# A change to a kernel

A Trainium2 kernel in raw Bass. Each change is traced through the code before it is run; then its result is given, and at the end why.

## The inputs

From the reference program:

~~~python
kernel_name = 'mk_conv_preact_d2_conv_nhwc768_r2_94e408'
~~~

The reference program's inputs, by name, type and shape:

~~~text
x: float32 [4, 32, 32, 384]
L0_conv_in_proj_w: float32 [384, 384]
L0_conv_conv_w: float32 [192, 1, 3, 3]
L0_conv_conv_b: float32 [192]
L0_conv_x_proj_w: float32 [4, 56, 192]
L0_conv_dt_projs_w: float32 [4, 192, 24]
L0_conv_dt_projs_b: float32 [4, 192]
L0_conv_A_logs: float32 [768, 16]
L0_conv_Ds: float32 [768]
L0_conv_out_norm_g: float32 [192]
L0_conv_out_norm_b: float32 [192]
L0_conv_out_proj_w: float32 [384, 192]
L1_conv_w_qkv: float32 [384, 1152]
L1_conv_b_qkv: float32 [1152]
L1_conv_w_proj: float32 [384, 384]
L1_conv_b_proj: float32 [384]
L1_conv_rel_pos_h: float32 [95, 32]
L1_conv_rel_pos_w: float32 [95, 32]
~~~

## The kernel

This version passes the check below. Parts that the changes do not touch are left out, as marked.

~~~python
import itertools
from contextlib import ExitStack
import concourse.bass as bass
from concourse import mybir
P = 128
B, IMG, C = 4, 32, 384
L = IMG * IMG
CT = C // P
HALF = L // 2
DI, NST, RANK, DIRS = 192, 16, 24, 4
SEQ = DIRS * DI // P
XT = 64
ITEMS = SEQ * NST
PAIR = 2 * NST
NH, HD = 12, 32
HG = P // HD
GROUPS = NH // HG
QB = L // P
STEPS = QB * HG
HEAD_DMAS = 10
HALF_HEAD = HD // 2
REL = 2 * IMG - 1
ATT_SCALE = float(HD) ** -0.5
# ... lines 24 to 41 left out
             ("norm", 1): 10, ("norm", 2): 11, ("split", 0): 81, ("split", 1): 82}
DVE_MID = {("centre", 0): 27, ("centre", 1): 28, ("scale", 0): 34, ("scale", 1): 34.5, ("add", 0): 44, ("add", 1): 45,
           ("add", 2): 46, ("add", 3): 47, ("add", 4): 48, ("add", 5): 49, ("add", 6): 50, ("moments",): 50.5,
           ("var",): 55, ("norm", 0): 60, ("norm", 1): 61, ("norm", 2): 62}
ACT_FRONT = {("rstd",): 8, ("xh",): 16, ("pad",): 40, ("z", 0): 60, ("z", 1): 64.5,
             ("sig", 0, 0): 43, ("sig", 0, 1): 47, ("sig", 0, 2): 49, ("sig", 1, 0): 60.5, ("sig", 1, 1): 63.5,
             ("sig", 1, 2): 65, ("sig", 2, 0): 61, ("sig", 2, 1): 64, ("sig", 2, 2): 65.5, ("sig", 3, 0): 70,
             ("sig", 3, 1): 72, ("sig", 3, 2): 75, ("ucopy", 0): 54, ("ucopy", 1): 59, ("ucopy", 2): 67,
             ("ucopy", 3): 69, ("dts",): 74, ("brows",): 79, ("bchi",): 80}
ACT_MID = {("yf", 0): 11, ("yf", 1): 24, ("sq", 0): 29, ("sq", 1): 30, ("rstd",): 33, ("affine", 0): 37,
           ("affine", 1): 38, ("rstd2",): 56}
POOL_FRONT = {("cap", 0): 45, ("u", 0): 51, ("cap", 1): 62, ("cap", 2): 62.5, ("u", 1): 66.5, ("gate", 0): 68,
              ("cap", 3): 71, ("gate", 1): 77}
POOL_MID = {("gate", 0): 41, ("gate", 1): 42}
for _m, _items in enumerate(TAP_ITEMS):
    for _j, _at in enumerate(_items):
        ACT_FRONT[("tap", _m, _j)] = _at
        if _j:
            POOL_FRONT[("add", _m, _j)] = _at + 2
SP_FRONT = {("next_x",): 72, ("z_store",): 79, ("b_store",): 83, ("bcs",): 87}
SP_MID = {("x_load",): 1, ("z_load",): 2, ("x1_store",): 53, ("xn2_store",): 67}
def due(table, i):
    return sorted((job for job, at in table.items() if i <= at < i + 1), key=table.get)
def in_order(table):
    return sorted(table, key=table.get)
F32 = mybir.dt.float32
BF16 = mybir.dt.bfloat16
U8 = mybir.dt.uint8
ALU = mybir.AluOpType
ACT = mybir.ActivationFunctionType
AX_X = mybir.AxisListType.X
KEPT = {
    "group_mean": (3 * P, C), "ident": (P, P), "to_low": (P, P), "to_high": (P, P), "chan_mean": (P, P),
    "w_out": (2 * P, C),
}
SCAN_MATS = {"w_in": (3 * P, C), "w_xdbl": (3 * P, 2 * P), "w_dt": (P, SEQ * P)}
ATT_MATS = {"w_qkv": (3 * P, 3 * C), "cos": (P, L), "sin": (P, L), "head_rows": (NH, C),
            "rel_h": (P, REL * HG), "rel_w": (P, REL * HG), "w_proj": (3 * P, C)}
COLS = {
    "conv_w": 2 * 9, "conv_b": 2, "dt_b": SEQ, "a_log": SEQ * NST, "skip": 2 * DIRS,
    "norm_g": 2, "norm_b": 2, "b_qkv": 9, "b_proj": 3,
}
class Signal:
    def __init__(self, sem, unit=1):
        self.sem, self.unit = sem, unit
    def after(self, b, n):
        return n * self.unit
    def at(self, n):
        return n * self.unit
def build(nc, x, mats, cols, sel_in, onehot, b_rows, z_rows, x1, xn2, out):
    ctx = ExitStack()
    with ctx:
        def sb(name, shape, dt=F32):
            return ctx.enter_context(nc.sbuf_tensor(name, shape, dt))
        def signal(name, per_image=0, unit=1):
            return Signal(ctx.enter_context(nc.semaphore(name)), unit)
        X = sb("residual", [P, CT, L])
        XN = sb("normed", [P, CT, L])
        W = {}
        for name, (rows, width) in KEPT.items():
            W[name] = sb(name, [min(rows, P), max(rows // P, 1), width])
        COL = {name: sb(name, [P, width]) for name, width in COLS.items()}
        SEL = sb("sel", [3 * 2 * NST, NST, P], BF16)
        one = sb("one", [P, 1])
        eps = sb("eps", [P, 1])
        shift = sb("shift", [P, 1])
        a_neg = sb("a_neg", [P, SEQ * NST])
        a_inf = sb("a_inf", [P, SEQ * NST])
        skip_sum = sb("skip_sum", [P, 2])
        bk_scaled = sb("bk_scaled", [P, GROUPS])
        bn, mv, gs, g_tmp, g_rstd = [[sb(f"{name}_{r}", shape) for r in range(2)] for name, shape in (
            ("bn", [P, CT, 2, 6]), ("mv", [P, CT, 2]), ("gs", [P, CT, 2]), ("g_tmp", [P, CT]), ("g_rstd", [P, CT]))]
        neg_max = sb("neg_max", [P, 4])
        MATS_A, MATS_B = 39 * L, 28 * L
        MASK_AT = MATS_A + sum(max(rows // P, 1) * width for rows, width in SCAN_MATS.values())
        arena = sb("arena", [P, max(MASK_AT + L // 4, 42 * L)])
        PS = ctx.enter_context(nc.psum_tensor("PS", [P, 8 * HALF], F32))
        def banks(k, n=2):
            return PS[:, k * HALF:(k + n) * HALF]
        JOB, C_PSUM, DA, Y_PSUM = banks(0), banks(2), banks(4), banks(6)
        PADDED = JOB
        def place_mats(which, at):
            for name, (rows, width) in which.items():
                k = max(rows // P, 1)
                W[name] = arena[0:min(rows, P), at:at + k * width].rearrange("p (k c) -> p k c", k=k)
                at += k * width
            return at
        place_mats(SCAN_MATS, MATS_A)
        place_mats(ATT_MATS, MATS_B)
        def slots(k, n=1):
# ... lines 132 to 143 left out
        ACC, TMP = slots(28, 2), slots(30, 2)
        XH, EZ = slot(32), slot(38)
        E0, BROWS = XH, XH
        ZS = slots(33, 2)
        XP = slot(35)[:, 0:(IMG // 2 + 2) * IMG]
# ... lines 149 to 153 left out
        def sig_home(which):
            return (E0, E0[:, 0:HALF], EZ, E0[0:XT, :])[which]
# ... lines 156 to 166 left out
        QX = from_mats(19, HG)
        KX = from_mats(23, 2).rearrange("p n l -> p (n l)").rearrange("p (j k) -> p j k", j=HG)
# ... lines 169 to 171 left out
        QKC = from_mats(8, 3)
        RELC = from_mats(30, 2)
# ... lines 174 to 180 left out
        columns = signal("columns_loaded", unit=16)
        first_mats = signal("first_mats", unit=16)
        consts = signal("consts_loaded", unit=16)
        prep = signal("consts_prepared")
        a_exp = ctx.enter_context(nc.semaphore("a_exp"))
        image_done = ctx.enter_context(nc.semaphore("image_done"))
        clearing = ctx.enter_context(nc.semaphore("clearing"))
        image_open = ctx.enter_context(nc.semaphore("image_open"))
        out_stored = ctx.enter_context(nc.semaphore("out_stored"))
        normed_loaded = ctx.enter_context(nc.semaphore("normed_loaded"))
        att_loaded = signal("att_loaded", unit=16)
        onehot_loaded = signal("onehot_loaded", unit=16)
        xn_loaded = signal("xn_loaded", unit=16)
        gn1_stats, gn1_psum, gn1_var, gn1_rstd = [signal(f"gn1_{k}") for k in ("stats", "psum", "var", "rstd")]
        xn_normed = signal("xn_normed")
        xh_psum, xh_saved = signal("xh_psum"), signal("xh_saved")
        pad_psum, xp_saved = signal("pad_psum"), signal("xp_saved")
        pads_zero = signal("pads_zero")
        z_psum, z_saved, z_gated = signal("z_psum"), signal("z_saved"), signal("z_gated")
        z_stored = signal("z_stored", unit=16)
        tap_ready, tap_added = signal("tap_ready"), signal("tap_added")
        sig_exp, sig_capped, sig_ready = signal("sig_exp"), signal("sig_capped"), signal("sig_ready")
        u_gated, u_ready = signal("u_gated"), signal("u_ready")
        dts_psum, dts_saved = signal("dts_psum"), signal("dts_saved")
        bc_psum, b_saved = signal("bc_psum"), signal("b_saved")
        bc_hi, bc_rest, bc_mid, bc_lo = signal("bc_hi"), signal("bc_rest"), signal("bc_mid"), signal("bc_lo")
        bcs_loaded, b_stored = signal("bcs_loaded", unit=16), signal("b_stored", unit=16)
        b_loaded = [signal(f"b_loaded_{r}", unit=16) for r in range(R3)]
        dt_full, dt_free = signal("dt_full"), signal("dt_free")
        c_full = signal("c_full")
        soft_e, soft_ln, soft_q, soft_q2, soft_q3, soft_log = [
            signal(f"soft_{k}") for k in ("e", "ln", "q", "q2", "q3", "log")]
        delta_ready, du_ready = signal("delta_ready"), signal("du_ready")
        da_ready, dbu_ready, scan_done = signal("da_ready"), signal("dbu_ready"), signal("scan_done")
        hc_ready, acc_done, y_saved = signal("hc_ready"), signal("acc_done"), signal("y_saved")
        xr_loaded, z_loaded = signal("xr_loaded", unit=16), signal("z_loaded", unit=16)
        y_psum, yf_saved = signal("y_psum"), signal("yf_saved")
        mean_psum, yc_ready, sq_ready, var_psum = [signal(k) for k in ("mean_psum", "yc_ready", "sq_ready", "var_psum")]
        rstd_ready, ys_ready, ya_ready, yg_ready = [
            signal(k) for k in ("rstd_ready", "ys_ready", "ya_ready", "yg_ready")]
        op_psum, x_added = signal("op_psum"), signal("x_added")
        gn2_stats, gn2_psum, gn2_var, gn2_rstd = [signal(f"gn2_{k}") for k in ("stats", "psum", "var", "rstd")]
        x1_stored, xn2_ready, xn2_stored = signal("x1_stored", unit=16), signal("xn2_ready"), signal("xn2_stored", unit=16)
        dve_a, act_a = signal("dve_a"), signal("act_a")
        x_loaded = signal("x_loaded", unit=16)
        v_psum = signal("v_psum", QB)
        v_saved = signal("v_saved", QB)
        proj_psum = signal("proj_psum", 4 * GROUPS)
        raw_saved = signal("raw_saved", 4 * GROUPS)
        cos_done = signal("cos_done", 4 * GROUPS)
        sin_done = signal("sin_done", 4 * GROUPS)
        rope_ready = signal("rope_ready", 4 * GROUPS)
        rel_psum = signal("rel_psum", 6)
        rel_saved = signal("rel_saved", 6)
        relh_psum = signal("relh_psum", 2 * GROUPS)
        relh_saved = signal("relh_saved", 2 * GROUPS)
        head_loaded = [signal(f"head{j}_loaded", HEAD_DMAS * GROUPS, 16) for j in range(HG)]
        s_psum = signal("s_psum", STEPS * GROUPS)
        max_done = signal("max_done", STEPS * GROUPS)
        exp_done = signal("exp_done", STEPS * GROUPS)
        pt_psum = signal("pt_psum", STEPS * GROUPS)
        pt_saved = [signal(f"pt_saved_{r}", STEPS * GROUPS // 2) for r in range(2)]
        o_psum = signal("o_psum", QB * GROUPS)
        o_saved = signal("o_saved", QB * GROUPS)
        rs_ready = signal("rs_ready", 3)
        rt_psum = signal("rt_psum", 4)
        rt_saved = signal("rt_saved", 4)
        rb_psum = signal("rb_psum", 2 * GROUPS)
        on_ready = signal("on_ready", 2 * GROUPS)
        pj_psum = signal("pj_psum", 2 * CT)
        pj_read = signal("pj_read", 2 * CT)
        dve_step = signal("dve_step")
        def steps(eng, sig):
            count = [0]
            def link(ins):
                count[0] += 1
                ins.then_inc(sig.sem, 1)
                eng.wait_ge(sig.sem, count[0])
            return link
        per_image = range(x_loaded.sem.num, dve_step.sem.num + 1)
        def leave_image(eng, b):
            eng.sem_inc(image_done, 1)
            eng.wait_ge(image_open, b + 1)
        def step_banks(n):
            return banks((0, 4, 2)[n % 3])
        def scores_place(s):
            return step_banks(s if s < 3 else 2 * s - 2)
        def turned_place(s):
            return step_banks(2 * s + 3)
        PREPARED = [(0, "q"), (0, "k"), (1, "q"), (2, "q"), (1, "k"), (2, "k")]
        PLACE = {(0, "q"): 0, (0, "k"): 1, (1, "q"): 0, (2, "q"): 2, (1, "k"): 1, (2, "k"): 1}
        JOBS = [[("proj", n) for n in range(4)] + [("rel", 0), ("rel", 1), ("relh", 0), ("relh", 1)],
                [("proj", n) for n in range(4, 10)] + [("rel", n) for n in range(2, 6)]
                + [("relh", n) for n in range(2, 6)],
                [("proj", 10), ("proj", 11)]]
        START = [(m, ()) for m in range(4)] + [(None, (0, 1)), (4, (2, 3)), (5, (4, 5)), (6, ()), (7, ()),
                                               (None, (6, 7))]
        JOB_AT = [{k: m for m, k in enumerate([2, 4, 6, 8, 10, 12, 16, 18, 20, 22, 24, 25, 26, 27])}, {6: 0, 10: 1}, {}]
        ROPE_FOR, REL_FOR = [4, 10, 12], [2, 6, 6]
        def job_bank(phase, m):
            return 7 if phase else 4 + m % 4
        def last_use(n):
            return n - 4 if n < 6 else n - 2
# ... lines 284 to 289 stand in the diff
            return slice(h * HALF, (h + 1) * HALF)
        N_COLUMNS = len(COLS) + 1
        LATER = [name for name in KEPT if name != "group_mean"]
        N_CONST, PREPARED_BY = len(LATER) + 1, 5
        block = ctx.enter_context(nc.Block())
        @block.sync
        def _(sp):
            def load_mats(which, sig):
                for name in which:
                    rows = which[name][0]
                    at = W[name][:, :, :] if name in KEPT else W[name]
                    sp.dma_start(at, mats[name].rearrange("(k p) c -> p k c", k=max(rows // P, 1))
                                 ).then_inc(sig.sem, 16)
            def load_image(dst, src, i, sem):
                sp.dma_start(dst, src[i:i + 1, :, :].rearrange("o (k p) l -> p (o k) l", p=P)).then_inc(sem, 16)
            def front(f, what):
                if what == "next_x":
                    sp.wait_ge(z_psum.sem, z_psum.at(2 * f + 2))
                    if f + 1 < B:
                        load_image(XN[:, :, :], x, f + 1, xn_loaded.sem)
                    else:
                        sp.wait_ge(xn2_stored.sem, xn2_stored.at(1))
                        load_image(XN[:, :, :], xn2, 0, normed_loaded)
                elif what == "z_store":
                    sp.wait_ge(z_gated.sem, z_gated.at(2 * f + 2))
                    sp.dma_start(z_rows[f, 0:P, :], ZS[:, 0, :]).then_inc(z_stored.sem, 16)
                    sp.dma_start(z_rows[f, P:DI, :], ZS[0:XT, 1, :]).then_inc(z_stored.sem, 16)
                elif what == "b_store":
                    sp.wait_ge(b_saved.sem, b_saved.at(f + 1))
                    for g in range(2):
                        sp.dma_start(b_rows[f, 32 * g:32 * g + 32, :], BROWS[64 * g:64 * g + 32, :]
                                     ).then_inc(b_stored.sem, 16)
                else:
                    for part, ready in enumerate((bc_hi, bc_mid, bc_lo)):
                        sp.wait_ge(ready.sem, ready.at(f + 1))
                        for g in range(2):
                            sp.dma_start(BCS[f % 2][32 * part:32 * part + 32, g, :],
                                         BCP[64 * g + 32:64 * g + 64, part, :]).then_inc(bcs_loaded.sem, 16)
            def mid(m, what):
                if what == "x_load":
# ... lines 330 to 332 left out
                elif what == "z_load":
                    if m + 2 <= B:
                        sp.wait_ge(z_stored.sem, z_stored.at(2 * min(m + 2, B)))
                    for j, rows in ((0, slice(0, P)), (1, slice(P, DI))):
# ... lines 337 to 354 left out
                    row = 32 * (t // 3) + NST * order + n
                    sp.dma_start(BSB[rows, i % R3, :],
                                 b_rows[b, row:row + 1, :].to_broadcast([rows.stop - rows.start, L])
                                 ).then_inc(b_loaded[i % R3].sem, 16)
            load_image(XN[:, :, :], x, 0, xn_loaded.sem)
            for name in COLS:
                sp.dma_start(COL[name][:, :], cols[name]).then_inc(columns.sem, 16)
            load_mats({"group_mean": KEPT["group_mean"]}, columns)
            load_mats(SCAN_MATS, first_mats)
            load_mats({name: KEPT[name] for name in LATER}, consts)
            sp.dma_start(SEL[:, :, :], sel_in).then_inc(consts.sem, 16)
            for what, in in_order(SP_FRONT):
                front(0, what)
            for b in range(B):
                for i in range(ITEMS):
                    if b + 1 < B:
                        for what, in due(SP_FRONT, i):
                            front(b + 1, what)
                    if b:
                        for what, in due(SP_MID, i):
                            mid(b - 1, what)
                    load_b(b, i)
                    if b + 1 == B and i == 70:
                        sp.wait_ge(op_psum.sem, op_psum.at(2 * CT * (B - 1)))
                        load_mats(ATT_MATS, att_loaded)
            mid(B - 1, "x_load")
            sp.wait_ge(dbu_ready.sem, dbu_ready.at(ITEMS * B))
            mid(B - 1, "z_load")
            sp.wait_ge(acc_done.sem, acc_done.at(ITEMS * B))
            for j in range(HG):
                for h in range(2):
                    sp.dma_start(KX[64 * h + HD:64 * h + 2 * HD, j, :], onehot[:, h * HALF:(h + 1) * HALF]
                                 ).then_inc(onehot_loaded.sem, 16)
            mid(B - 1, "x1_store")
            mid(B - 1, "xn2_store")
            sp.wait_ge(x1_stored.sem, x1_stored.at(B))
            sp.wait_ge(xn2_stored.sem, xn2_stored.at(B))
            sp.sem_inc(out_stored, 2 * 16)
            with sp.Fori(0, B) as b:
# ... lines 394 to 418 stand in the diff
                sp.dma_start(XN[:, :, :], xn2[bass.ds((b + 1) % B, 1), :, :].rearrange("o (k p) l -> p (o k) l", p=P)
                             ).then_inc(normed_loaded, 16)
                for h in range(2):
                    sp.wait_ge(pj_read.sem, pj_read.after(b, CT * (h + 1)))
                    at = slice(h * HALF, (h + 1) * HALF)
                    sp.dma_start(out[bass.ds(b, 1), :, at].rearrange("o (k p) l -> p (o k) l", p=P), OUT[:, :, at]
                                 ).then_inc(out_stored, 16)
                sp.wait_ge(image_done, 4 * b + 4)
                sp.sem_inc(clearing, 1)
                sp.sem_clear(per_image)
                sp.sem_inc(image_open, 1)
            sp.wait_ge(out_stored, 2 * 16 * (B + 1))
            sp.wait_ge(normed_loaded, 16 * (B + 1))
        @block.tensor
        def _(pe):
            def half_product(dst, h, pairs):
                for k, (lhs, rhs) in enumerate(pairs):
                    last = pe.matmul(dst, lhs, rhs(h), start=(k == 0), stop=(k == len(pairs) - 1))
                return last
            def product(dst, pairs):
                for h in range(2):
                    for k, (lhs, rhs) in enumerate(pairs):
                        last = pe.matmul(dst[:, half(h)], lhs, rhs(h), start=(k == 0), stop=(k == len(pairs) - 1))
                return last
            def flat(ap):
                return lambda h: ap[:, h * HALF:(h + 1) * HALF]
            def add_halves(dst, lhs, rhs, start, stop):
                for h in range(2):
                    last = pe.matmul(dst[:, half(h)], lhs, rhs[:, half(h)], start=start, stop=stop,
                                     skip_group_check=True)
                return last
            def group_stats(r):
                for m in range(CT):
                    near = [k for k in range(CT) if abs(k - m) <= 1]
                    for k in near:
                        last = pe.matmul(JOB[:, 2 * m:2 * m + 2], W["group_mean"][:, k, m * P:(m + 1) * P],
                                         mv[r][:, k, :], start=(k == near[0]), stop=(k == near[-1]),
                                         skip_group_check=True)
                return last
            xn = [flat(XN[:, k, :]) for k in range(CT)]
            low, high, idn, cm = [W[name][:, 0, :] for name in ("to_low", "to_high", "ident", "chan_mean")]
            def front(f, what, *args):
# ... lines 461 to 474 left out
                elif what == "pad":
# ... lines 476 to 480 left out
                    for part, row, first_row, n_rows in ((0, 1, 0, 15), (1, 0, 15, 16), (0, 16, 15, 2), (1, 16, 31, 1)):
                        last = pe.matmul(PADDED[XT * part:XT * part + XT, row * IMG:(row + n_rows) * IMG],
# ... lines 483 to 486 left out
                elif what == "z":
# ... lines 488 to 496 left out
                    c0, rows = ((DI, P), (DI + P, XT))[part]
# ... lines 498 to 513 left out
            def mid(m, what, *args):
# ... lines 515 to 517 left out
                if what == "y":
# ... lines 519 to 529 left out
                    else:
                        last = add_halves(JOB[0:XT, :], (idn, low)[k][:, 0:XT], YSB[:, k + 1, :], k == 0, k == 1)
                    if k == 2 - j:
                        last.then_inc(y_psum.sem, 1)
                elif what == "mean":
# ... lines 535 to 538 left out
                    else:
                        last = add_halves(JOB, cm[0:XT, :], yf(m, 1)[0:XT, :], False, True)
                        last.then_inc(mean_psum.sem, 1)
                elif what == "var":
# ... lines 543 to 546 left out
                    else:
                        last = add_halves(JOB, cm[0:XT, :], sq(m, 1)[0:XT, :], False, True)
                        last.then_inc(var_psum.sem, 1)
                elif what == "out":
# ... lines 551 to 558 left out
                    half_product(banks(k % 2, 1), h, [
                        (W["w_out"][:, 0, c * P:(c + 1) * P], flat(yf(m, 0))),
                        (W["w_out"][0:XT, 1, c * P:(c + 1) * P], flat(yf(m, 1)[0:XT, :]))]).then_inc(op_psum.sem, 1)
# ... lines 562 to 588 left out
            def c_product(b, i):
# ... lines 590 to 597 left out
                if len(parts) == 1:
                    first = parts[0][1] * XT
# ... lines 600 to 642 left out
            with pe.Fori(0, B) as b:
# ... lines 644 to 651 left out
                job_saved = {"proj": raw_saved, "rel": rel_saved, "relh": relh_saved}
                def job(phase, m, blocks=()):
# ... lines 654 to 659 left out
                    dst = banks(job_bank(phase, m), 1)
                    if kind == "proj":
# ... lines 662 to 664 left out
                        half_product(dst, h, [(W["w_qkv"][:, k, c0:c0 + P], xn[k]) for k in range(CT)]
                                     ).then_inc(proj_psum.sem, 1)
                    elif kind == "relh":
                        g, h = divmod(n, 2)
                        pe.wait_ge(rope_ready.sem, rope_ready.after(b, (2, 6, 8)[g]))
                        for r in range(IMG // 2):
                            at = h * IMG // 2 + r
                            t, row = divmod(r, HG)
                            last = pe.matmul(dst[IMG * row:IMG * row + IMG, t * P:(t + 1) * P],
                                             QKC[:, PLACE[g, "q"], at * IMG:(at + 1) * IMG],
# ... lines 675 to 677 left out
                    else:
                        pe.wait_ge(rope_ready.sem, rope_ready.after(b, 2 if n < 2 else 8))
                        part, groups, lines = (n, 1, IMG // 2) if n < 2 else (n - 2, 2, IMG // 4)
                        grid = QKC[:, 0:2 * groups - 1:2, :].rearrange("p g (h w) -> p g h w", h=IMG)
                        for r in range(lines):
                            at = part * lines + r
                            last = pe.matmul(dst[:, r * groups * IMG:(r + 1) * groups * IMG],
# ... lines 685 to 693 left out
                def scores(s):
                    g, k = divmod(s, STEPS)
                    qb, j = divmod(k, HG)
                    if qb == 0:
                        pe.wait_ge(head_loaded[j].sem, head_loaded[j].after(b, HEAD_DMAS * (g + 1)))
                    if s == 1:
                        pe.wait_ge(rel_saved.sem, rel_saved.after(b, 2))
# ... lines 701 to 704 left out
                    for h in range(2):
                        rows = slice(2 * HD * h, 2 * HD * h + 2 * HD)
                        last = pe.matmul(scores_place(s)[:, h * HALF:(h + 1) * HALF],
                                         QX[rows, j, qb * P:(qb + 1) * P], KX[rows, j, :], start=True, stop=True)
                    last.then_inc(s_psum.sem, 1)
                def turn_probs(s):
                    pe.wait_ge(exp_done.sem, exp_done.after(b, s + 1))
                    if s + 1 < STEPS * GROUPS:
# ... lines 713 to 718 left out
                def weigh(n, part, parts=2):
# ... lines 720 to 725 left out
                    for t in range(part * QB // parts, (part + 1) * QB // parts):
                        for j in range(HG):
                            head = HG * g + j
                            last = pe.matmul(banks(6, 1)[HD * j:HD * j + HD, (n % 2) * P:(n % 2 + 1) * P],
                                             V[:, t, head * HD:(head + 1) * HD], PT[:, n % 2, j, t, :],
# ... lines 731 to 733 left out
                def late(job):
                    if job[0] == "sums":
                        k, h = divmod(job[1], 2)
                        heads = slice(0, 2 * HG) if k == 0 else slice(2 * HG, 3 * HG)
                        pe.wait_ge(rs_ready.sem, rs_ready.after(b, 1 if k == 0 else h + 2))
                        if job[1] == 0:
                            pe.wait_ge(raw_saved.sem, raw_saved.after(b, 4 * GROUPS))
# ... lines 741 to 769 left out
                for m, blocks in START:
                    if m is None:
# ... lines 772 to 779 left out
                for s in range(STEPS * GROUPS):
                    g, k = divmod(s, STEPS)
                    if s + 2 < STEPS * GROUPS:
# ... lines 783 to 785 left out
                    if g + 1 == GROUPS and k in LATE_AT:
# ... lines 787 to 789 left out
                    if s + 1 == STEPS * GROUPS:
# ... lines 791 to 795 left out
                wait_turned_saved(STEPS * GROUPS - 2)
                project(2, (0, 1))
                late(("norm", 2, 1))
                weigh(QB * GROUPS - 1, 0, 1)
                pe.wait_ge(on_ready.sem, on_ready.after(b, 2 * GROUPS))
# ... lines 801 to 804 left out
        def _(dve):
# ... lines 806 to 817 left out
            def stats(r, src, k, h):
                return dve.bn_stats(bn[r][:, k, h, :], src[:, k, half(h)])
# ... lines 820 to 830 left out
            def normalise(r, src, k):
                return dve.tensor_scalar(src[:, k, :], src[:, k, :], gs[r][:, k, 0:1], g_rstd[r][:, k:k + 1],
# ... lines 833 to 863 left out
            def mid(m, what, *args):
                if what == "centre":
                    j, = args
                    rows = slice(0, (P, XT)[j])
# ... lines 868 to 871 left out
                elif what == "scale":
                    j, = args
                    rows = slice(0, (P, XT)[j])
# ... lines 875 to 878 left out
                elif what == "add":
# ... lines 880 to 882 left out
                    if k < 2 * CT:
                        h, c = divmod(k, CT)
                        dve.wait_ge(op_psum.sem, op_psum.at(2 * CT * m + k + 1))
                        dve.tensor_tensor(X[:, c, half(h)], X[:, c, half(h)], banks(k % 2, 1), ALU.add
# ... lines 887 to 959 left out
            with dve.Fori(0, B) as b:
                link = steps(dve, dve_step)
                def job(phase, m):
                    kind, n = JOBS[phase][m]
                    src = banks(job_bank(phase, m), 1)
                    if kind == "proj":
                        h, raw = n % 2, RAW[n if n < 4 else n % 2]
                        dve.wait_ge(raw_saved.sem, raw_saved.after(b, n + 1))
                        if n >= 2:
                            dve.wait_ge(rope_ready.sem, rope_ready.after(b, n - 1))
                        dve.tensor_tensor(RT2[0:XT, h, :], raw[XT:P, :], W["sin"][XT:P, 0, half(h)], ALU.mult)
                        dve.tensor_tensor(RT2[XT:P, h, :], raw[0:XT, :], W["sin"][0:XT, 0, half(h)], ALU.mult
                                          ).then_inc(sin_done.sem, 1)
                    elif kind == "rel":
# ... lines 974 to 976 left out
                        if n == 2:
                            for loaded in head_loaded:
                                dve.wait_ge(loaded.sem, loaded.after(b, HEAD_DMAS))
                        part, groups, lines = (n, 1, IMG // 2) if n < 2 else (n - 2, 2, IMG // 4)
                        at = slice(part * lines, (part + 1) * lines)
                        dst = RELC[:, 0:groups, :].rearrange("p g (h w) -> p g h w", h=IMG)[:, :, :, at]
                        src = src.rearrange("p (w g h) -> p g h w", g=groups, h=IMG)
                        for g in range(groups):
                            last = dve.tensor_copy(dst[:, g], src[:, g])
                        last.then_inc(rel_saved.sem, 1)
                    elif kind == "relh":
                        g, h = divmod(n, 2)
                        dve.wait_ge(relh_psum.sem, relh_psum.after(b, n + 1))
                        dve.tensor_copy(RELH[g][:, half(h)].rearrange("p (t j k) -> p t j k", j=HG, k=IMG),
                                        src.rearrange("p (t k j) -> p t j k", j=HG, k=IMG)
# ... lines 992 to 999 left out
                def late(job):
                    if job[0] == "sums":
# ... lines 1002 to 1004 left out
                        if job[1] == 0:
                            for loaded in head_loaded:
                                dve.wait_ge(loaded.sem, loaded.after(b, HEAD_DMAS * GROUPS))
                        dve.tensor_copy(RT[0:rows, half(h)], banks(7, 1)[0:rows, :]).then_inc(rt_saved.sem, 1)
                    elif job[0] == "norm":
# ... lines 1010 to 1012 left out
                        link(dve.tensor_tensor(OT[:, g, half(h)], OT[:, g, half(h)], banks(7, 1), ALU.mult))
                        dve.tensor_scalar(OT[:, g, half(h)], OT[:, g, half(h)], COL["b_qkv"][:, 6 + g:7 + g], None,
                                          ALU.add).then_inc(on_ready.sem, 1)
                    else:
# ... lines 1017 to 1020 left out
                        dve.scalar_tensor_tensor(out=OUT[:, m, half(h)], in0=banks(7 if h == 0 else m, 1),
                                                 scalar=COL["b_proj"][:, m:m + 1], in1=X[:, m, half(h)],
                                                 op0=ALU.add, op1=ALU.add).then_inc(pj_read.sem, 1)
                def invert_sums(which):
                    last_step = (2 * STEPS, 2 * STEPS + STEPS // 2, 3 * STEPS)[which]
# ... lines 1026 to 1029 left out
                def biased_scores(s):
                    g, k = divmod(s, STEPS)
                    qb, j = divmod(k, HG)
                    dve.wait_ge(s_psum.sem, s_psum.after(b, s + 1))
# ... lines 1034 to 1046 left out
                for s in range(STEPS * GROUPS):
                    g, k = divmod(s, STEPS)
# ... lines 1049 to 1054 left out
                    if g + 1 == GROUPS and k - 2 in LATE_AT:
                        late(LATE_AT[k - 2])
                    if g + 1 == GROUPS:
                        if k == 2:
                            invert_sums(0)
                        elif k == STEPS // 2 + 2:
                            invert_sums(1)
                save_turned(STEPS * GROUPS - 2)
# ... lines 1063 to 1067 left out
        def _(act):
# ... lines 1069 to 1083 left out
            def tap(f, m, j):
                n = TAPS[j]
                w = COL["conv_w"][:, 9 * m + n:9 * m + n + 1]
                src = (XH, XP)[m].rearrange("p (h w) -> p h w", w=IMG)
                rows = (IMG, IMG // 2)[m]
                if j == 0:
                    ready = (xh_saved, xp_saved)[m]
                    act.wait_ge(ready.sem, ready.at(f + 1))
# ... lines 1092 to 1095 left out
                    act.activation(acc, src[:, m:m + rows, :], ACT.Identity, bias=COL["conv_b"][:, m:m + 1], scale=w
                                   ).then_inc(tap_ready.sem, 1)
                    return
                dst, dy, dx = tap_region(f, m, j)
# ... lines 1100 to 1104 left out
                act.activation(dst[:, y0:y1, x0:x1], src[:, y0 + dy + m:y1 + dy + m, x0 + dx:x1 + dx], ACT.Copy, scale=w
                               ).then_inc(tap_ready.sem, 1)
            def sigmoid(f, which, q):
                src, dst = (ACC[:, 0, :], ACC[:, 1, 0:HALF], ZS[:, 0, :], ZS[0:XT, 1, :])[which], sig_home(which)
                if q == 0:
# ... lines 1110 to 1117 left out
                    act.activation(dst, src, ACT.Exp, scale=-1.0).then_inc(sig_exp.sem, 1)
                elif q == 1:
                    act.wait_ge(sig_capped.sem, sig_capped.at(4 * f + which + 1))
                    link(act.activation(dst, dst, ACT.Ln, bias=one[0:dst.shape[0], 0:1]))
                else:
                    act.activation(dst, dst, ACT.Exp, scale=-1.0).then_inc(sig_ready.sem, 1)
            def copy_u(f, k):
                act.wait_ge(u_gated.sem, u_gated.at(2 * f + 1 + k // 2))
                u1, u2 = u_tile(f, 1), u_tile(f, 2)
                if k == 0:
                    if f:
                        act.wait_ge(du_ready.sem, du_ready.at(SEQ * (f - 1) + 4))
                    act.activation(grid(u1[XT:P, :]), by_column(U01[0:XT, 0, :]), ACT.Copy)
                elif k == 1:
                    act.activation(grid(u2[0:XT, :]), by_column(U01[XT:P, 0, :]), ACT.Copy)
                else:
                    for h in range(2):
                        src = ACC[XT * h:XT * h + XT, 1, 0:HALF]
                        if k == 2:
                            act.activation(u1[0:XT, half(h)], src, ACT.Copy)
                        else:
                            last = act.activation(grid(u2[XT:P, :])[:, :, h * (IMG // 2):(h + 1) * (IMG // 2)],
                                                  by_column(src), ACT.Copy)
                    if k == 3:
                        last.then_inc(u_ready.sem, 1)
            def front(f, what, *args):
# ... lines 1144 to 1151 left out
                elif what == "pad":
# ... lines 1153 to 1155 left out
                    act.activation(XP[0:XT, IMG:(last_row + 1) * IMG], PADDED[0:XT, IMG:(last_row + 1) * IMG], ACT.Copy)
                    act.activation(XP[XT:P, 0:last_row * IMG], PADDED[XT:P, 0:last_row * IMG], ACT.Copy
                                   ).then_inc(xp_saved.sem, 1)
                elif what == "z":
# ... lines 1160 to 1165 left out
                    rows = (P, XT)[part]
# ... lines 1167 to 1184 left out
            def mid(m, what, *args):
                rows = slice(0, (P, XT)[args[0]]) if args else None
# ... lines 1187 to 1239 left out
            def save_sums_of_pair(pair):
                act.wait_ge(acc_done.sem, acc_done.at(PAIR * (pair + 1)))
                j = pair % 3
                straight, turned = (slice(0, (P, XT, 0)[j]), slice((P, XT, 0)[j], P))
# ... lines 1244 to 1274 left out
            with act.Fori(0, B) as b:
# ... lines 1276 to 1302 left out
                for m, blocks in START:
                    if m is not None:
# ... lines 1305 to 1307 left out
                for s in range(STEPS * GROUPS):
                    g, k = divmod(s, STEPS)
# ... lines 1310 to 1320 left out
                save_turned(STEPS * GROUPS - 3)
                save_sums(QB * GROUPS - 2)
                save_turned(STEPS * GROUPS - 1)
                save_sums(QB * GROUPS - 1)
                leave_image(act, b)
        @block.gpsimd
        def _(pool):
            def front(f, what, *args):
                if what == "add":
                    m, j = args
                    rows = (IMG, IMG // 2)[m]
                    src, dy, dx = tap_region(f, m, j)
# ... lines 1333 to 1339 left out
                    pool.tensor_tensor(acc, acc, src[:, y0:y1, x0:x1], ALU.add).then_inc(tap_added.sem, 1)
# ... lines 1341 to 1353 left out
                else:
                    part, = args
                    rows = (P, XT)[part]
# ... lines 1357 to 1359 left out
            def mid(m, what, *args):
                j, = args
                rows = (P, XT)[j]
# ... lines 1363 to 1366 left out
                                   ).then_inc(yg_ready.sem, 1)
            def delta(tile):
                pool.wait_ge(soft_log.sem, soft_log.at(tile + 1))
                pool.tensor_tensor(DELTA[:, tile % 2, :], DELTA[:, tile % 2, :], SR, ALU.add
                                   ).then_inc(delta_ready.sem, 1)
            def times_u(tile):
                b, s = divmod(tile, SEQ)
                pool.wait_ge(u_ready.sem, u_ready.at(b + 1))
                pool.wait_ge(delta_ready.sem, delta_ready.at(tile + 1))
                pool.tensor_tensor(DU[:, tile % 2, :], DELTA[:, tile % 2, :], u_tile(b, TILE_ORDER[s] % 3), ALU.mult
                                   ).then_inc(du_ready.sem, 1)
            def times_b(at):
                tile, n = divmod(at, NST)
                if n == 0:
                    pool.wait_ge(du_ready.sem, du_ready.at(tile + 1))
                pool.wait_ge(b_loaded[at % R3].sem, b_loaded[at % R3].at(b_count(at)))
                if at >= R3:
                    pool.wait_ge(scan_done.sem, scan_done.at(at - R3 + 1))
                pool.tensor_tensor(DBU[:, at % R3, :], DU[:, tile % 2, :], BSB[:, at % R3, :], ALU.mult
                                   ).then_inc(dbu_ready.sem, 1)
            for job in in_order(POOL_FRONT):
                front(0, *job)
            delta(0)
            times_u(0)
            for b in range(B):
                for i in range(ITEMS):
                    n, tile = i % NST, (ITEMS * b + i) // NST + 1
                    times_b(ITEMS * b + i)
                    if n == DELTA_AT and tile < SEQ * B:
                        delta(tile)
                    if n == DU_AT and tile < SEQ * B:
                        times_u(tile)
                    if b + 1 < B:
                        for job in due(POOL_FRONT, i):
                            front(b + 1, *job)
                    if b:
                        for job in due(POOL_MID, i):
                            mid(b - 1, *job)
            for job in in_order(POOL_MID):
# ... lines 1406 to 1411 stand in the diff
                    pool.wait_ge(raw_saved.sem, raw_saved.after(b, n + 1))
                    pool.tensor_tensor(RT1[:, h, :], RAW[n if n < 4 else n % 2], W["cos"][:, 0, at], ALU.mult
                                       ).then_inc(cos_done.sem, 1)
                    pool.wait_ge(cos_done.sem, cos_done.after(b, n + 1))
                    pool.wait_ge(sin_done.sem, sin_done.after(b, n + 1))
                    if n in (4, 10):
                        for loaded in head_loaded:
# ... lines 1419 to 1424 stand in the diff
        return [(slice(0, XT), 0), (slice(XT, P), 1)]
    return [(slice(0, P), 0 if t % 3 == 0 else 1)]
def b_count(at):
    return sum(len(b_parts(TILE_ORDER[k // NST % SEQ])) for k in range(at % R3, at + 1, R3))
def kernel(x, L0_conv_in_proj_w, L0_conv_conv_w, L0_conv_conv_b, L0_conv_x_proj_w, L0_conv_dt_projs_w,
           L0_conv_dt_projs_b, L0_conv_A_logs, L0_conv_Ds, L0_conv_out_norm_g, L0_conv_out_norm_b,
           L0_conv_out_proj_w, L1_conv_w_qkv, L1_conv_b_qkv, L1_conv_w_proj, L1_conv_b_proj,
           L1_conv_rel_pos_h, L1_conv_rel_pos_w):
    import ml_dtypes
    import numpy as np
    import concourse.bacc as bacc
    from concourse.bass_utils import run_bass_kernel_spmd
    f = np.float32
    def halves(v, twice=False):
        v = np.asarray(v)
        o = np.zeros((P, 2) + v.shape[1:], f)
        o[:, 0] = v[:P]
        o[:XT, 1] = v[P:]
        if twice:
            o[XT:, 1] = v[P:]
        return o
    def tiles(v):
        return np.ascontiguousarray(np.asarray(v).reshape(-1, P).T)
    mats, cols = {}, {}
    mats["w_in"] = np.asarray(L0_conv_in_proj_w).T
    xp = np.asarray(L0_conv_x_proj_w)
    w = np.zeros((2, DI, 2 * P), f)
    for k in range(DIRS):
        order = k % 2
        w[order, :, 32 * k:32 * k + RANK] = xp[k, :RANK].T
        for c in range(2):
            at = P + 64 * (k // 2) + 32 * c + NST * (k % 2)
            w[order, :, at:at + NST] = xp[k, RANK + NST * c:RANK + NST * (c + 1)].T
    mats["w_xdbl"] = np.concatenate([w[0], w[1]])
    wd = np.zeros((P, DIRS * DI), f)
    for k in range(DIRS):
        wd[32 * k:32 * k + RANK, DI * k:DI * (k + 1)] = np.asarray(L0_conv_dt_projs_w)[k].T
    mats["w_dt"] = wd
    wo = np.zeros((2 * P, C), f)
# ... lines 1464 to 1466 left out
    paired = HD * (pos % XT // HALF_HEAD) + 2 * (pos % HALF_HEAD) + pos // XT
    qkv_order = np.arange(3 * C)
    for k in range(2 * GROUPS):
# ... lines 1470 to 1474 left out
    freqs = (1.0 / np.power(f(10000.0), np.arange(0, HD, 4, dtype=f) / f(HD))).astype(f)
    tok = np.arange(L)
    ang = np.concatenate([(tok % IMG).astype(f)[:, None] * freqs, (tok // IMG).astype(f)[:, None] * freqs], 1)
    mats["cos"] = np.cos(ang).T[pos % HALF_HEAD]
    mats["sin"] = np.sin(ang).T[pos % HALF_HEAD] * np.where(pos < XT, 1, -1)[:, None]
    mats["ident"] = np.eye(P)
    mats["to_low"] = np.eye(P, k=-XT)
    mats["to_high"] = np.eye(P, k=XT)
    mats["chan_mean"] = np.full((P, P), 1.0 / DI)
    hr = np.zeros((NH, C), f)
    hr[ch // HD, ch] = 1.0
    mats["head_rows"] = hr
    for name, table in (("rel_h", L1_conv_rel_pos_h), ("rel_w", L1_conv_rel_pos_w)):
        rel = np.zeros((HG, HD, REL, HG), f)
# ... lines 1489 to 1500 left out
    sel = np.zeros((3, 2, NST, NST, 2, XT), f)
# ... lines 1502 to 1526 left out
~~~

## The check

Each version is built for the chip and then run in the instruction-level simulator with its race detector on. The run must end, and the outputs must be finite and agree with the reference within bounds. A version can fail by a data race, a semaphore race, a deadlock, NaN or inf, wrong values, a read of memory that it has not written, or a refusal by the build. The simulator fills memory that was never written with NaN and refuses most reads of bytes that still belong to an earlier tile. The race detector takes semaphore waits and drains, with what follows from them, as order. Queue order serves between TensorE's matmuls and transposes, except in the row-tile case below; on another engine it does not order a compute instruction's write after an earlier compute instruction's read, whatever the distance. It also counts as data races, when nothing orders them, two engines on one PSUM bank and 32-partition quadrant, reads included; two matmuls from different row tiles of one tiling mode into one bank and quadrant; and two Pool instructions in which different Q7 cores both read or both write the same 16 partitions, the cores being counted from each operand's start partition. A wait on an engine's compute instruction covers its earlier compute instructions. Most reads of SBUF or PSUM bytes last written under another tensor's name are refused, padding included.

## Change 1, to the kernel above

~~~diff
--- before.py
+++ after.py
@@ -284,6 +284,17 @@
         LATE = [("sums", 0), ("norm", 0, 0), ("norm", 1, 0), ("sums", 1), ("norm", 0, 1), ("norm", 1, 1),
                 None, None, None, ("sums", 2), ("norm", 2, 0), ("proj", 0, 0), ("proj", 1, 0), ("proj", 2, 0)]
         LATE_AT = {2 * m + 2: job for m, job in enumerate(LATE) if job}
+        def operands(g, j):
+            copies = [[], [], [(QX[2 * HD * h + HD:2 * HD * h + 2 * HD, j, :], RELC[j::HG, g // 2, :])
+                               for h in range(2)]]
+            for h in range(2):
+                for odd in range(2):
+                    at = XT * odd + HALF_HEAD * j
+                    rows = slice(2 * HD * h + HALF_HEAD * odd, 2 * HD * h + HALF_HEAD * (odd + 1))
+                    copies[0].append((QX[rows, j, :], QKC[at:at + HALF_HEAD, PLACE[g, "q"], :]))
+                    copies[1].append((KX[rows, j, :], QKC[at:at + HALF_HEAD, PLACE[g, "k"], half(h)]))
+            return copies
+        OWN_HEADS = {"sp": range(HG // 2), "pool": range(HG // 2, HG)}
         def norm_count(g, h):
             return 2 * h + g + 1 if g < 2 else 5 + h
         def half(h):
@@ -394,25 +405,15 @@
                 sp.wait_ge(out_stored, 2 * 16 * (b + 1))
                 sp.dma_start(X[:, :, :], x1[bass.ds(b, 1), :, :].rearrange("o (k p) l -> p (o k) l", p=P)
                              ).then_inc(x_loaded.sem, 16)
-                def operands(g, j):
-                    copies = [[], [], [(QX[2 * HD * h + HD:2 * HD * h + 2 * HD, j, :], RELC[j::HG, g // 2, :])
-                                       for h in range(2)]]
-                    for h in range(2):
-                        for odd in range(2):
-                            at = XT * odd + HALF_HEAD * j
-                            rows = slice(2 * HD * h + HALF_HEAD * odd, 2 * HD * h + HALF_HEAD * (odd + 1))
-                            copies[0].append((QX[rows, j, :], QKC[at:at + HALF_HEAD, PLACE[g, "q"], :]))
-                            copies[1].append((KX[rows, j, :], QKC[at:at + HALF_HEAD, PLACE[g, "k"], half(h)]))
-                    return copies
                 for k, (ready, count) in enumerate(((rope_ready, 2), (rope_ready, 4), (rel_saved, 2))):
                     sp.wait_ge(ready.sem, ready.after(b, count))
-                    for j in range(HG):
+                    for j in OWN_HEADS["sp"]:
                         for dst, src in operands(0, j)[k]:
                             sp.dma_start(dst, src).then_inc(head_loaded[j].sem, 16)
                 for g in range(1, GROUPS):
                     sp.wait_ge(rope_ready.sem, rope_ready.after(b, ROPE_FOR[g]))
                     sp.wait_ge(rel_saved.sem, rel_saved.after(b, REL_FOR[g]))
-                    for j in range(HG):
+                    for j in OWN_HEADS["sp"]:
                         sp.wait_ge(s_psum.sem, s_psum.after(b, STEPS * g - HG + j + 1))
                         for dst, src in itertools.chain(*operands(g, j)):
                             sp.dma_start(dst, src).then_inc(head_loaded[j].sem, 16)
@@ -1406,6 +1407,19 @@
                 mid(B - 1, *job)
             pool.wait_ge(att_loaded.sem, att_loaded.at(len(ATT_MATS)))
             with pool.Fori(0, B) as b:
+                def load_first(k):
+                    ready, count = ((rope_ready, 2), (rope_ready, 4), (rel_saved, 2))[k]
+                    pool.wait_ge(ready.sem, ready.after(b, count))
+                    for j in OWN_HEADS["pool"]:
+                        for dst, src in operands(0, j)[k]:
+                            pool.dma_start(dst, src).then_inc(head_loaded[j].sem, 16)
+                def load_group(g):
+                    pool.wait_ge(rope_ready.sem, rope_ready.after(b, ROPE_FOR[g]))
+                    pool.wait_ge(rel_saved.sem, rel_saved.after(b, REL_FOR[g]))
+                    for j in OWN_HEADS["pool"]:
+                        pool.wait_ge(s_psum.sem, s_psum.after(b, STEPS * g - HG + j + 1))
+                        for dst, src in itertools.chain(*operands(g, j)):
+                            pool.dma_start(dst, src).then_inc(head_loaded[j].sem, 16)
                 for n in range(2 * len(PREPARED)):
                     tensor, h = divmod(n, 2)
                     at = slice(h * HALF, (h + 1) * HALF)
@@ -1419,6 +1433,12 @@
                             pool.wait_ge(loaded.sem, loaded.after(b, HEAD_DMAS * (1 if n == 4 else 2)))
                     pool.tensor_tensor(QKC[:, PLACE[PREPARED[tensor]], at], RT1[:, h, :], RT2[:, h, :], ALU.add
                                        ).then_inc(rope_ready.sem, 1)
+                    if n in (1, 3):
+                        load_first(n // 2)
+                    if n == 3:
+                        load_first(2)
+                    if n in (9, 11):
+                        load_group(1 if n == 9 else 2)
                 leave_image(pool, b)
 def b_parts(t):
     if t % 3 == 1:
~~~

### Trace

1. Hunks in order.
 - Hunk 1 moves `operands(g, j)` up into `build` and adds `OWN_HEADS`: sp gets heads 0 and 1, pool gets heads 2 and 3. It touches QX, KX, QKC, RELC.
 - Hunk 2 drops the local `operands` on sp and narrows both sp loops to `OWN_HEADS["sp"]`. It touches `head_loaded[0..1]`.
 - Hunk 3 adds `load_first(k)` and `load_group(g)` on the Pool engine. They wait on rope_ready, rel_saved and s_psum, and increment `head_loaded[2..3]`.
 - Hunk 4 calls them after rotations n = 1, 3, 9 and 11.

2. Names. `operands` uses `half`, PLACE, QX, KX, QKC and RELC. `def half(h)` stands a few lines below in `build` and is called only later, inside the engine blocks, so the closure resolves. `b` in the helpers is the Pool `Fori` variable. `ROPE_FOR` and `REL_FOR` are in `build`. This closes.

3. Count of copies. For one (g, j): `copies[0]` has 4 entries, `copies[1]` 4, `copies[2]` 2, total 10 = HEAD_DMAS. HG = 128 // 32 = 4, so `range(2)` and `range(2, 4)` cover every head once. Each semaphore reaches 160, 320 and 480 over three groups, as before. Every increment of one head semaphore comes from one issuing engine.

4. Legality. The sources and destinations are SBUF. The old copies ran from sp, and the Trainium skill ties casting DMAs to GpSimd, so no restriction is added for these plain copies. `RELC[j::HG, g // 2, :]` steps dim 0 only. The longest copy is 32 partitions by 1024 columns, a few dozen runs, and no transpose is asked for. Nothing here makes Pool illegal as issuer.

5. Software descriptors need the 16 KiB SBUF carveout. Does the kernel leave it? X and XN take 24576 bytes, the KEPT matrices 4608 + 4·512 + 3072 = 9728, COLS 584, SEL 4096, a_neg and a_inf 768. The arena is max(39936 + 2688 + 256, 43008) = 43008 words, 172032 bytes. These make 211784. The pairs bn, mv, gs, g_tmp, g_rstd take 2·(144 + 24 + 24 + 12 + 12) = 432, and one, eps, shift, skip_sum, bk_scaled, neg_max 48. The total is 212264, below about 208 KiB. The change allocates nothing, and the carveout fits beside it.

6. First trip on Pool, group 0. n = 0 and 1 write QKC slot 0 (`PLACE[0,"q"]`), rope_ready 1 and 2. `load_first(0)` waits rope_ready 2, which is Pool's own completion, and then reads slot 0. n = 2 and 3 write slot 1; `load_first(1)` waits 4. So the DMA reads of QKC follow the writes by a wait, not by queue order.

7. `load_first(2)` waits rel_saved 2 before n = 4. Is this a cycle? PE rel 0 and 1 wait rope_ready 2. DVE in phase 0 runs proj 0 to 3; proj 3 waits rope_ready 2, and then come rel 0 and 1. The `if n == 2` wait on head_loaded belongs to rel 2. Nothing printed on the way to rel_saved 2 needs rope_ready 5. In addition, the old Pool at n = 4 waited for all ten copies of each head, which themselves needed rel_saved 2. No cycle arises.

8. Overwrites. n = 4 and 5 write slot 0 for (1, "q"); before the add Pool waits every head at 10 DMAs, including its own. n = 8 and 9 write slot 1 under the same wait. n = 6 and 7 use slot 2. At n = 10, slot 1 is rewritten for (2, "k") after a wait for 20 DMAs. DVE rel 2 rewrites RELC only after all heads reach 10. Group 2 reads RELC[:, 1], and no rel job writes those bytes again until the next image. Each reader is covered.

9. Middle trip: `load_group(1)` after n = 9 waits rope_ready 10, rel_saved 6 and then s_psum 32 − 4 + j + 1, that is 31 and 32. Head j's last scores in group 0 are step 28 + j, so QX and KX rows are free.
 Deadlock question: Pool now computes the cosine product of n = 10 after s_psum 32. Does group 0 need it? `JOB_AT[0]` ends phase 1, with proj 9 at k = 12, the last rel at k = 22 and relh up to k = 27; relh waits at most rope_ready 6 there, rel 8. Proj 10 is phase 2, m = 0, at k = 6 of group 1. So steps 0 to 31 need nothing from n = 10.

10. Last trip: `load_group(2)` after n = 11 waits rope_ready 12, rel_saved 6, s_psum 63 and 64. Proj 11 is at k = 10 of group 1, and group 1 steps need only head_loaded at 20, which step 9 issued. Pool has no rotation left afterwards, only `leave_image`. It does not hold anyone.

11. Semaphore race on intermediate values. Could group 1 increments of head 2 meet a wait for 10? PE passes its wait for 10 before issuing step 2, and s_psum 31 follows it. DVE's wait for 10 precedes rel_saved 3, and the load waits rel_saved 6. Pool's own wait at n = 4 precedes. For 20, Pool's wait at n = 10 precedes `load_group(2)`, and PE's wait at group 1 precedes s_psum 63. Each wait has one set of increments.

12. Clearing. sp clears `per_image` after image_done 4·b + 4. PE waits all heads at 30 before group 2 scores, so every Pool DMA has landed before PE leaves. Pool leaves only after its waits. The next image's waits come after `image_open`.

13. First image: sp waited acc_done and other signals before its loop, and Pool did not. Are QX and KX free of the scan phase? Pool reaches its first copy after raw_saved and sin_done; by those, ACT, DVE and, through proj_psum, PE are past their scan work. DMA loads of that phase (BSB, BCS, gate rows) were consumed by engines that waited on them, and the stores of z and b rows precede the matching loads. The onehot copies fill KX rows 32..63 and 96..127, while head copies fill 0..31 and 64..95, which are disjoint.

14. Later images: sp's copies followed `sp.wait_ge(out_stored, 2 * 16 * (b + 1))`, and Pool has no such wait of its own before its copies. This matters only if OUT shares bytes with QX or KX of heads 2 and 3. The placement of OUT is left out. The printed wait stands directly before the load of X, and DVE writes OUT with X as `in1`; nothing printed puts OUT on QX. The question stays open as a residual risk.

15. Weighing. Counts, reads of QKC and RELC, reuse of QX and KX, semaphore thresholds and progress all close on printed lines. The riskiest new access is the Pool DMA into QX and KX for groups 1 and 2, closed by `pool.wait_ge(s_psum.sem, s_psum.after(b, STEPS * g - HG + j + 1))`. The open point is the lost out_stored order, which would be a data race if OUT overlapped QX. The forecast is that the version passes.

Verdict before the run: it passes the check (chance of passing: 75 in 100).

### Result

The version deadlocked.

~~~text
DeadlockException: Deadlock detected!
simulate(): machine quiescent with 23 timeline(s) still parked — deadlock:
  core 0 I-10173: parked on SemWait { wait: SyncWait { sync_type: semaphore, id: 203, ant_name: Some("s_psum"), wait_mode: sem_ge_imm, wait_value: Some(3), wait_reg: None }, receive_overhead_ns: 7 }
  core 0 I-1133: parked on SemWait { wait: SyncWait { sync_type: semaphore, id: 194, ant_name: Some("rope_ready"), wait_mode: sem_ge_imm, wait_value: Some(10), wait_reg: None }, receive_overhead_ns: 0 }
  core 0 I-12356: parked on SemWait { wait: SyncWait { sync_type: semaphore, id: 204, ant_name: Some("max_done"), wait_mode: sem_ge_imm, wait_value: Some(3), wait_reg: None }, receive_overhead_ns: 8 }
  core 0 I-14368: parked on Pool's wait for descriptor-ring space: semaphore 201 is at 64 and must reach 1024, the software DGE's count for a DMA issued earlier. If it was cleared without a dma_reset, or decremented other than by inc_swdge_sem(mode="sub"), Pool hangs here on hardware too.
[cut]
~~~

## Trying a fix

The Pool line says that semaphore 201 stands at 64 and must reach 1024. The message names 203 as `s_psum`; counting back through the declarations makes 201 `head_loaded[2]`, which change 1 moved to `pool.dma_start(dst, src)`. An image adds 3·10·16 = 480 to it. Two images and the four copies of `load_first(0)` give 960 + 64 = 1024, so this is the third image. `sp.sem_clear(per_image)` zeroed the semaphore twice, while the software DGE's count ran on. Step 12 judged the clear only by landed data. Heads 2 and 3 need semaphores that are never cleared, with waits that count on over the images, as `out_stored` has. Redefining `after` for the list reaches every waiter; `head_loaded` moves as one list. The message is cut after this line.

~~~diff
--- before.py
+++ after.py
@@ -223,4 +223,7 @@
         x1_stored, xn2_ready, xn2_stored = signal("x1_stored", unit=16), signal("xn2_ready"), signal("xn2_stored", unit=16)
         dve_a, act_a = signal("dve_a"), signal("act_a")
+        head_loaded = [signal(f"head{j}_loaded", unit=16) for j in range(HG)]
+        for loaded in head_loaded:
+            loaded.after = lambda b, n: 16 * HEAD_DMAS * GROUPS * b + 16 * n
         x_loaded = signal("x_loaded", unit=16)
         v_psum = signal("v_psum", QB)
@@ -235,5 +238,4 @@
         relh_psum = signal("relh_psum", 2 * GROUPS)
         relh_saved = signal("relh_saved", 2 * GROUPS)
-        head_loaded = [signal(f"head{j}_loaded", HEAD_DMAS * GROUPS, 16) for j in range(HG)]
         s_psum = signal("s_psum", STEPS * GROUPS)
         max_done = signal("max_done", STEPS * GROUPS)
~~~

Declared before `x_loaded`, the four semaphores fall outside `per_image`, so they agree with the software DGE's count and end at 4·480 = 1920. Waits become 480·b + 16·n, in the same form as `4 * b + 4`. Next-image increments still follow `image_open`. The risks are a left-out use with another `b`, the added register expressions, and a race in later images that the deadlock hid. These weigh less than the exact match of 1024. Chance of passing: 83 in 100.

The patched version passed the check.

The run confirms that the deadlock is gone in the simulator; it was not run on a chip. The patch cures the fault and adds no order between copies. It moves more than needed: the forecast's "the four semaphores" agreeing with the software DGE's count holds for heads 2 and 3 alone, since sp issues heads 0 and 1. "Reaches every waiter" guesses at left-out lines. Step 12 also weighed `image_open`, not "only" landed data. That heads 2 and 3 "need semaphores that are never cleared" was too strong: the message faults a clear without a `dma_reset`, and a clear with one was not tried.

## Why change 1 failed

The deciding rule comes from the message: Pool's software DGE keeps its own count for a completion semaphore, and a clear without `dma_reset` does not reset that count. Here Pool needed ring space and waited for 1024, which the twice cleared semaphore, at 64 in an image that adds at most 480, could not reach. Before the change sp issued these copies; by the Trainium skill's DMA page, their descriptors came from hardware. The message says that Pool hangs on hardware too.

The trace in hindsight. Step 12 went wrong. It reached `per_image` and asked whether every Pool DMA had landed and whether waits followed `image_open`. It assumed that a semaphore with no copy in flight may be cleared, whoever issued the copies.

Step 5 came near: it named the software descriptors' carveout, but treated it as space and never asked how ring entries are reclaimed. Step 3 counted the increments of one image and did not carry them across the clear. Steps 6 to 11 traced waits within one image, so a failure in the third was out of view, and the progress claims of steps 7, 9 and 10 left out Pool's own wait for ring space. Step 4's "Nothing here makes Pool illegal as issuer" holds for the copies themselves, which Pool still issues in the patched version; the step did not weigh the clear of their completion semaphore. Step 9 has a false count: relh 4 and 5 also run in phase 1, with g = 2, and by `(2, 6, 8)[g]` they wait for rope_ready 8, not at most 6. Its conclusion does not turn on this, since rope_ready 8 comes from n = 7. Step 15 was false where it said that semaphore thresholds and progress all close.

The printed code had the makings: `per_image = range(x_loaded.sem.num, dve_step.sem.num + 1)` includes `head_loaded`, and the change puts `pool.dma_start` on it. The ring rule itself is not in the code.

The open question of step 14 stands unchanged in the patched version, which met no race there in the simulator.

To carry over. Wherever Pool issues DMA copies, check whether their completion semaphore is cleared without a `dma_reset`, or decremented other than by `inc_swdge_sem(mode="sub")`, since by the message the software DGE's running count then no longer matches the semaphore. Trace several images, because the mismatch here stopped Pool only in the third.
